# A change to a kernel

A Trainium2 kernel in Tile for eight cores.

## The inputs

From the reference program:

~~~python
kernel_name = 'mk_decoder_preln_d1_seqx_r4_b7de1d'
~~~

The reference program's inputs, by name, type and shape, before any split over the cores:

~~~text
x: bfloat16 [2, 512, 1024]
ctx_4096: bfloat16 [2, 1024, 1024]
L0_attn_W_in: bfloat16 [4096, 1024]
L0_attn_conv_w: bfloat16 [2048, 4]
L0_attn_conv_b: bfloat16 [2048]
L0_attn_Wx: bfloat16 [96, 2048]
L0_attn_dt_ln_w: bfloat16 [64]
L0_attn_b_ln_w: bfloat16 [16]
L0_attn_c_ln_w: bfloat16 [16]
L0_attn_Wdt: bfloat16 [2048, 64]
L0_attn_dt_bias: bfloat16 [2048]
L0_attn_A: bfloat16 [2048, 16]
L0_attn_D_param: bfloat16 [2048]
L0_attn_W_out: bfloat16 [1024, 2048]
L0_xattn_x1_scale: bfloat16 [1]
L0_xattn_x1_zp: bfloat16 [1]
L0_xattn_x2_scale: bfloat16 [1]
L0_xattn_x2_zp: bfloat16 [1]
L0_ffn_w_gate: bfloat16 [2752, 1024]
L0_ffn_w_up: bfloat16 [2752, 1024]
L0_ffn_w_down: bfloat16 [1024, 2752]
~~~

## The kernel

This version passes the check below.

~~~python
from contextlib import ExitStack
import concourse.bass as bass
import concourse.tile as tile
from concourse import mybir
from concourse.replica_groups import PhysicalAddress, logical_to_physical_core_id
from concourse.kernels.custom_comms.operand import get_peer_info
from concourse.dve_ops import TENSOR_TENSOR_REDUCE_ADD_MAX
BF = mybir.dt.bfloat16
F16 = mybir.dt.float16
F32 = mybir.dt.float32
U8 = mybir.dt.uint8
ALU = mybir.AluOpType
ACT = mybir.ActivationFunctionType
AX = mybir.AxisListType
ALL = [list(range(8))]
MAGIC = 1536.0
def input_shard_spec():
    q4 = ("core_b", "hbm")
    all8 = ("core_a", "core_b", "hbm")
    return {
        "x": ("core_a", None, None),
        "ctx_4096": ("core_a", None, None),
        "L0_attn_conv_w": (q4, None),
        "L0_attn_conv_b": (q4,),
        "L0_attn_Wx": (None, q4),
        "L0_attn_Wdt": (q4, None),
        "L0_attn_dt_bias": (q4,),
        "L0_attn_A": (q4, None),
        "L0_attn_D_param": (q4,),
        "L0_attn_W_out": (all8, None),
        "L0_ffn_w_gate": (all8, None),
        "L0_ffn_w_up": (all8, None),
        "L0_ffn_w_down": (all8, None),
    }
def peers(arm):
    rank = arm.logical % 8
    chip = [PhysicalAddress.from_phys(logical_to_physical_core_id(arm.logical - rank + r, arm.node_id_4), node_id=arm.node_id_4)
            for r in range(8)]
    return rank, chip, lambda a, b: get_peer_info(chip[a], chip[b]).peer_dma_mask
def to_rank0(tc, cc, sem, dst, src):
    for arm in tc.SwitchCoreId([mybir.EngineType.Pool], n=128):
        rank, chip, mask = peers(arm)
        cc.remote_dma(dst[:, rank], src, remote_sem=sem, pid=chip[0].pnc, routing_id=chip[0].rid, dma_engine_mask=mask(rank, 0))
        if rank == 0:
            cc.wait_inc(sem, sum(bin(mask(r, 0)).count("1") for r in range(8)), acquire=[dst])
def to_batch(tc, cc, sem, dst, src):
    for arm in tc.SwitchCoreId([mybir.EngineType.Pool], n=128):
        rank, chip, mask = peers(arm)
        group = range(rank - rank % 4, rank - rank % 4 + 4)
        for i in range(4):
            to = rank - rank % 4 + (rank + 1 + i) % 4
            cc.remote_dma(dst[:, rank % 4], src, remote_sem=sem, pid=chip[to].pnc, routing_id=chip[to].rid, dma_engine_mask=mask(rank, to))
        cc.wait_inc(sem, sum(bin(mask(r, rank)).count("1") for r in group), acquire=[dst])
def kernel(tc: tile.TileContext, ins: dict, outs: list) -> None:
    nc = tc.nc
    V, S, G, T = nc.vector, nc.scalar, nc.gpsimd, nc.tensor
    out = outs[0]
    pid = nc.partition_id()
    q = pid % 4
    b4 = (pid // 4) * 4
    es = ExitStack()
    P = es.enter_context(tc.sbuf_pool(name="P", bufs=1))
    X_es, O_es, SC_es, PRE_es = ExitStack(), ExitStack(), ExitStack(), ExitStack()
    XP = X_es.enter_context(tc.sbuf_pool(name="XP", bufs=1, side="right"))
    DR = es.enter_context(tc.tile_pool(name="DR", bufs=1, space=bass.MemoryType.DRAM))
    psY = es.enter_context(tc.psum_pool(name="psY", bufs=2))
    psT = es.enter_context(tc.psum_pool(name="psT", bufs=2))
    PSA_es, PSB_es = ExitStack(), ExitStack()
    psa = [PSA_es.enter_context(tc.psum_pool(name="psA", bufs=4))]
    def bank(shape=(128, 512), dt=F32):
        return psa[0].tile(list(shape), dt, name="bank")
    def ybank():
        return psY.tile([128, 512], F32, name="ybank")
    def tbank(dt=BF):
        return psT.tile([128, 1024], dt, name="tbank")
    def bcast(stream, dst, src, pattern="R p f -> S p R f", kind="repeat"):
        with tc.collective(replica_groups=ALL, shared_outs=[dst], sems=1, stream=stream) as cc:
            inc = cc.remote_dma_broadcast_einops(dst, src, remote_sem=cc.sems[0], **{kind: pattern})
            cc.wait_inc(cc.sems[0], inc, acquire=[dst])
    ident = P.tile([128, 128], BF, name="ident")
    ident16 = P.tile([128, 128], F16, name="ident16")
    ones = P.tile([128, 128], BF, name="ones")
    mhalf = P.tile([128, 8], F32, name="mhalf")
    nmagic = P.tile([128, 1], F32, name="nmagic")
    pmagic = P.tile([128, 1], F32, name="pmagic")
    qs_b = P.tile([128, 4], BF, name="qs_b")
    qs = P.tile([128, 4], F32, name="qs")
    qinv = P.tile([128, 4], F32, name="qinv")
    nzp = P.tile([128, 2], F32, name="nzp")
    s12 = P.tile([128, 1], F32, name="s12")
    s11 = P.tile([128, 1], F32, name="s11")
    A_sb = P.tile([128, 4, 16], F32, name="A_sb")
    vecs = P.tile([128, 12], F32, name="vecs")
    diagD = P.tile([128, 4, 128], BF, name="diagD")
    wdtT = P.tile([64, 4, 128], BF, name="wdtT")
    dtT = P.tile([64, 512], BF, name="dtT")
    bcn = P.tile([128, 4, 32], BF, name="bcn")
    CT = P.tile([16, 512], BF, name="CT")
    u = P.tile([128, 4, 512], BF, name="u")
    gate = P.tile([128, 4, 512], BF, name="gate")
    xo = P.tile([128, 1024], BF, name="xo")
    yrecv = [P.tile([128, 8, 128], BF, name=f"yrecv{c}") for c in range(4)]
    ys = [P.tile([128, 2, 512], BF, name=f"ys{i}") for i in range(2)]
    snds = {}
    def new_snd(tag):
        snds[tag] = P.tile([128, 2816], BF, name="snd_" + tag, tag="snd", bufs=2)
    ctxq = XP.tile([128, 8, 1024], BF, name="ctxq")
    V.memset(ones[:], 1.0)
    V.memset(mhalf[:], -0.5)
    for y in ys:
        V.memset(y[:], 0.0)
    V.memset(nmagic[:], -MAGIC)
    V.memset(pmagic[:], MAGIC)
    G.affine_select(out=ident[:], in_=ones[:], compare_op=ALU.is_equal, fill=0.0, base=0,
                    pattern=[[-1, 128]], channel_multiplier=1)
    S.preload_act_table_set("silu_and_others")
    PE_E, ACT_E, DVE_E, POOL_E, SP_E = (mybir.EngineType.PE, mybir.EngineType.Activation, mybir.EngineType.DVE,
                                        mybir.EngineType.Pool, mybir.EngineType.SP)
    def keep_warm(n, ps=None):
        ps = bank()[:] if ps is None else ps
        for _ in range(n):
            m = T.matmul(ps.rearrange("p (a t) -> p a t", a=4), ones[:], ones[:].unsqueeze(1).to_broadcast([128, 4, 128]), start=True, stop=True)
        return m
    RW_es, P2_es = ExitStack(), ExitStack()
    RW = RW_es.enter_context(tc.sbuf_pool(name="RW", bufs=1, side="right"))
    raw_g = RW.tile([128, 3, 1024], BF, name="raw_g", tag="gd", bufs=1)
    raw_u = RW.tile([128, 3, 1024], BF, name="raw_u")
    R2 = P2_es.enter_context(tc.sbuf_pool(name="PRE2", bufs=1, side="right"))
    xT = R2.tile([128, 8, 512], BF, name="xT")
    wTg = R2.tile([128, 4, 8, 128], BF, name="wTg")
    raw_o = R2.tile([128, 2048], BF, name="raw_o")
    craw67 = [R2.tile([128, 1024], BF, name=f"craw{k}") for k in (6, 7)]
    R = PRE_es.enter_context(tc.sbuf_pool(name="PRE", bufs=1))
    x_sb = R.tile([128, 4, 1024], BF, name="x_sb")
    xns = [R.tile([128, 1024], BF, name=f"xn{i}") for i in range(4)]
    dconv = R.tile([128, 2, 4, 128], BF, name="dconv")
    up = [R.tile([128, 516], BF, name=f"up{c}") for c in range(4)]
    wi = [R.tile([128, 1024], BF, name=f"wi{c}") for c in range(8)]
    wT = [R.tile([128, 8, 128], BF, name=f"wT{c}") for c in range(4)]
    craw = [R.tile([128, 1024], BF, name=f"craw{k}") for k in range(6)] + craw67
    acc = [R.tile([128, 512], F32, name=f"acc{c}") for c in range(2)]
    ms_all = tc.manual_schedule(engines={PE_E, ACT_E, DVE_E, POOL_E, SP_E})
    ms_all.__enter__()
    x, W_in, ctx = ins["x"], ins["L0_attn_W_in"], ins["ctx_4096"]
    def load_x(j):
        nc.sync.dma_start(out=x_sb[:, j, :], in_=x[0, j * 128:(j + 1) * 128, :])
    def load_wi(c):
        row = (c // 4) * 2048 + (c % 4) * 128
        nc.sync.dma_start(out=wi[c][:], in_=W_in[bass.ds(q * 512 + row, 128), :])
    def load_ctx(k):
        nc.sync.dma_start(out=craw[k][:], in_=ctx[0, k * 128:(k + 1) * 128, :])
    def load_gu(raw, nm):
        nc.sync.dma_start(out=raw[:, 0:2, :], in_=ins[nm][0:256, :].rearrange("(i p) k -> p i k", p=128))
        nc.sync.dma_start(out=raw[0:88, 2, :], in_=ins[nm][256:344, :])
    cw_b = R.tile([128, 4, 4], BF, name="cw_b")
    vec_b = R.tile([12, 128], BF, name="vec_b")
    wx_b = R.tile([96, 512], BF, name="wx_b")
    wdt_b = R.tile([128, 4, 64], BF, name="wdt_b")
    A_b = R.tile([128, 4, 16], BF, name="A_b")
    bcw_b = R.tile([128, 32], BF, name="bcw_b")
    dtw_b = R.tile([64, 1], BF, name="dtw_b")
    for j in range(3):
        load_x(j)
    load_wi(0)
    load_x(3)
    for c in range(1, 4):
        load_wi(c)
    nc.gpsimd.dma_start(out=cw_b[:], in_=ins["L0_attn_conv_w"].ap().rearrange("(c p) k -> p c k", p=128))
    nc.gpsimd.dma_start(out=vec_b[0:4, :], in_=ins["L0_attn_conv_b"].ap().rearrange("(c p) -> c p", p=128))
    nc.gpsimd.dma_start(out=vec_b[4:8, :], in_=ins["L0_attn_dt_bias"].ap().rearrange("(c p) -> c p", p=128))
    nc.gpsimd.dma_start(out=vec_b[8:12, :], in_=ins["L0_attn_D_param"].ap().rearrange("(c p) -> c p", p=128))
    for i, nm in enumerate(("x1_scale", "x1_zp", "x2_scale", "x2_zp")):
        nc.sync.dma_start(out=qs_b[:, i:i + 1], in_=ins["L0_xattn_" + nm][:].partition_broadcast(128))
    nc.sync.dma_start(out=wx_b[:], in_=ins["L0_attn_Wx"][:, :])
    load_ctx(0)
    load_gu(raw_g, "L0_ffn_w_gate")
    load_ctx(1)
    load_ctx(2)
    load_gu(raw_u, "L0_ffn_w_up")
    for c in range(4, 8):
        load_wi(c)
    load_ctx(3)
    load_ctx(4)
    nc.sync.dma_start(out=wdt_b[:], in_=ins["L0_attn_Wdt"].ap().rearrange("(c p) r -> p c r", p=128))
    nc.sync.dma_start(out=dtw_b[:], in_=ins["L0_attn_dt_ln_w"].ap().rearrange("(r o) -> r o", o=1))
    nc.sync.dma_start(out=bcw_b[:, 0:16], in_=ins["L0_attn_b_ln_w"][:].partition_broadcast(128))
    nc.sync.dma_start(out=bcw_b[:, 16:32], in_=ins["L0_attn_c_ln_w"][:].partition_broadcast(128))
    nc.sync.dma_start(out=A_b[:], in_=ins["L0_attn_A"].ap().rearrange("(c p) n -> p c n", p=128))
    load_ctx(5)
    def pow_rs(mv, pool, tag, s2=None):
        ve = pool.tile([128, 1], F32, name="ve" + tag)
        if s2 is None:
            V.tensor_scalar(ve[:], mv[:, 1:2], 1e-5, None, op0=ALU.add)
        else:
            V.tensor_scalar(ve[:], mv[:, 1:2], 1e-5, s2, op0=ALU.add, op1=ALU.mult)
        rs = pool.tile([128, 1], F32, name="rs" + tag)
        G.tensor_tensor(rs[:], ve[:], mhalf[:, 0:1], op=ALU.pow)
        return rs
    lst = [R.tile([128, 2, 6], F32, name=f"stx{j}") for j in range(4)]
    lmv = [R.tile([128, 2], F32, name=f"mvx{j}") for j in range(4)]
    lrs = [None] * 4
    a1 = R.tile([128, 4], F32, name="a1")
    def bn(j, i):
        V.bn_stats(lst[j][:, i, :], x_sb[:, j, i * 512:(i + 1) * 512])
    def fin(j):
        V.bn_aggr(lmv[j][:], lst[j][:])
        lrs[j] = pow_rs(lmv[j], R, f"x{j}")
    def norm_x(j):
        if j == 2:
            V.tensor_scalar(xns[j][:], x_sb[:, j, :], a1[:, 1:2], lrs[j][:], op0=ALU.add, op1=ALU.mult)
        else:
            V.tensor_scalar(xns[j][:], x_sb[:, j, :], lmv[j][:, 0:1], lrs[j][:], op0=ALU.subtract, op1=ALU.mult)
    def t_x(j, eng):
        pt = psY.tile([128, 1024], BF, name="ybank")
        for k in range(8):
            T.transpose(pt[:, k * 128:(k + 1) * 128], xns[j][:, k * 128:(k + 1) * 128], ident[:])
        return lambda: eng(xT[:, :, j * 128:(j + 1) * 128], pt[:].rearrange("p (k t) -> p k t", k=8))
    def t_wi(c, eng):
        pt = tbank()
        for k in range(8):
            T.transpose(pt[:, k * 128:(k + 1) * 128], wi[c][:, k * 128:(k + 1) * 128], ident[:])
        dst = wT[c][:] if c < 4 else wTg[:, c - 4, :, :]
        return lambda: eng(dst.rearrange("p k t -> p (k t)"), pt[:])
    pin = {}
    def inproj(c, hf):
        if hf == 0:
            pin[c] = bank()
        for k in range(8):
            T.matmul(pin[c][:, hf * 256:(hf + 1) * 256], wT[c][:, k, :], xT[:, k, hf * 256:(hf + 1) * 256],
                     start=(k == 0), stop=(k == 7))
    def evac_up(c, a=0, b=512):
        S.copy(up[c][:, 4 + a:4 + b], pin[c][:, a:b])
    def conv_s(c, a):
        S.activation(acc[c][:, a:a + 256], up[c][:, 1 + a:257 + a], ACT.Copy, scale=cw[:, c, 0:1])
    def conv_v(c, a, k):
        o = acc[c][:, a:a + 256]
        V.scalar_tensor_tensor(o, up[c][:, 1 + k + a:257 + k + a], cw[:, c, k:k + 1], o, op0=ALU.mult, op1=ALU.add)
    def absmax(am, i, p, w):
        V.tensor_reduce(am[0:w, i:i + 1], p, axis=AX.X, op=ALU.max, apply_absolute_value=True)
    def scale_fin(am, n, w, tag):
        if n > 1:
            V.tensor_reduce(am[0:w, n:n + 1], am[0:w, 0:n], axis=AX.X, op=ALU.max)
        a = am[0:w, n:n + 1] if n > 1 else am[0:w, 0:1]
        sw = RW.tile([128, 1], F32, name="sw" + tag)
        V.tensor_scalar(sw[0:w, :], a, 1.0 / 127.0, 1e-8, op0=ALU.mult, op1=ALU.max)
        iw = RW.tile([128, 1], F32, name="iw" + tag)
        V.reciprocal(iw[0:w, :], sw[0:w, :])
        return sw, iw
    GU = ((0, 128), (128, 128), (256, 88))
    DCH = ((0, 1024), (1024, 2048), (2048, 2752))
    am_g = [RW.tile([128, 1], F32, name=f"amg{i}") for i in range(3)]
    am_u = [RW.tile([128, 1], F32, name=f"amu{i}") for i in range(3)]
    am_d = RW.tile([128, 8], F32, name="amd")
    scales = {}
    def absmax_gu(raw, am, i):
        absmax(am[i], 0, raw[0:GU[i][1], i, :], GU[i][1])
    t16 = {}
    am_at = (0, 4, 2)
    am_h = RW.tile([128, 6], F32, name="amh")
    def amu_half(i):
        V.tensor_reduce(am_h[:, i:i + 1], raw_u[:, i // 2, i % 2 * 512:i % 2 * 512 + 512], axis=AX.X, op=ALU.max,
                        apply_absolute_value=True)
    def amu2_half(i):
        V.tensor_reduce(am_h[0:88, 2 + i:3 + i], raw_u[0:88, 2, i * 512:i * 512 + 512], axis=AX.X, op=ALU.max,
                        apply_absolute_value=True)
    def amu1_half(i):
        V.tensor_reduce(am_h[:, 4 + i:5 + i], raw_u[:, 1, i * 512:i * 512 + 512], axis=AX.X, op=ALU.max,
                        apply_absolute_value=True)
    for c in range(4):
        V.memset(up[c][:, 0:4], 0.0)
    keep_warm(12)
    S.activation(xns[2][:], x_sb[:, 2, :], ACT.Copy, accum_out=a1[:, 0:1])
    bn(0, 0)
    bn(0, 1)
    fin(0)
    bn(1, 0)
    bn(1, 1)
    V.tensor_scalar(a1[:, 1:2], a1[:, 0:1], -1.0 / 1024, None, op0=ALU.mult)
    fin(1)
    cw = R.tile([128, 2, 4], F32, name="cw")
    V.tensor_copy(cw[:], cw_b[:, 0:2, :])
    S.activation(xns[2][:], x_sb[:, 2, :], ACT.Square, bias=a1[:, 1:2], accum_out=a1[:, 2:3])
    norm_x(0)
    norm_x(1)
    V.tensor_scalar(a1[:, 3:4], a1[:, 2:3], 1.0 / 1024, 1e-5, op0=ALU.mult, op1=ALU.add)
    lrs[2] = R.tile([128, 1], F32, name="rsx2")
    G.tensor_tensor(lrs[2][:], a1[:, 3:4], mhalf[:, 0:1], op=ALU.pow)
    t_wi(0, S.copy)()
    keep_warm(3)
    t_x(0, V.tensor_copy)()
    t_wi(1, S.copy)()
    t_x(1, V.tensor_copy)()
    t_wi(2, S.copy)()
    norm_x(2)
    bn(3, 0)
    bn(3, 1)
    fin(3)
    G.affine_select(out=dconv[:], in_=cw_b[:, 2:4, :].unsqueeze(3).to_broadcast([128, 2, 4, 128]),
                    compare_op=ALU.is_equal, fill=0.0, base=0, pattern=[[0, 2], [0, 4], [-1, 128]], channel_multiplier=1)
    inproj(0, 0)
    evac_up(0, 0, 256)
    conv_s(0, 0)
    ex2 = t_x(2, S.copy)
    V.tensor_copy(qs[:], qs_b[:])
    V.reciprocal(qinv[:], qs[:])
    ex2()
    norm_x(3)
    V.tensor_scalar(nzp[:, 0:1], qs[:, 1:2], -1.0, None, op0=ALU.mult)
    V.tensor_scalar(nzp[:, 1:2], qs[:, 3:4], -1.0, None, op0=ALU.mult)
    t_wi(3, S.copy)()
    inproj(1, 0)
    evac_up(1, 0, 256)
    conv_s(1, 0)
    wxT = R.tile([128, 4, 96], BF, name="wxT")
    pt = tbank()
    T.transpose(pt[:, 0:12], vec_b[:], ident[0:12, 0:12])
    for c in range(4):
        T.transpose(pt[:, 128 + c * 96:128 + (c + 1) * 96], wx_b[:, c * 128:(c + 1) * 128], ident[0:96, 0:96])
    S.copy(wxT[:].rearrange("p c t -> p (c t)"), pt[:, 128:512])
    def silu_u(c, a, b, src):
        S.activation(u[:, c, a:b], src[:, a:b], ACT.Silu, bias=vecs[:, c:c + 1])
    inproj(2, 0)
    conv_v(0, 0, 1)
    absmax_gu(raw_g, am_g, 0)
    V.tensor_copy(vecs[:], pt[:, 0:12])
    conv_v(0, 0, 2)
    t_x(3, S.copy)()
    conv_v(0, 0, 3)
    for k in (1, 2, 3):
        conv_v(1, 0, k)
    inproj(3, 0)
    inproj(0, 1)
    silu_u(0, 0, 256, acc[0][:])
    evac_up(0, 256, 512)
    conv_s(0, 256)
    inproj(1, 1)
    evac_up(1, 256, 512)
    conv_s(1, 256)
    silu_u(1, 0, 256, acc[1][:])
    V.tensor_mul(s12[:], qs[:, 0:1], qs[:, 2:3])
    V.tensor_mul(s11[:], qs[:, 0:1], qs[:, 0:1])
    is12 = P.tile([128, 1], F32, name="is12")
    V.reciprocal(is12[:], s12[:])
    def ctx_quant(k, both=True):
        q8 = R.tile([128, 1024], U8, name="q8c", bufs=2)
        G.tensor_scalar(q8[:], craw[k][:], qinv[:, 2:3], qs[:, 3:4], op0=ALU.mult, op1=ALU.add)
        def finish():
            G.tensor_scalar(ctxq[:, k, :], q8[:], 1.0, nzp[:, 1:2], op0=ALU.mult, op1=ALU.add)
        if both:
            finish()
        return finish
    def conv_pe(c):
        pc = ybank()
        for k in range(4):
            T.matmul(pc[:], dconv[:, c - 2, k, :], up[c][:, 1 + k:513 + k], start=(k == 0), stop=(k == 3))
        return pc
    def quant_g(i, stage):
        r0, w = GU[i]
        if stage == 0:
            scales["g", i] = scale_fin(am_g[i], 1, w, f"g{i}")
            return
        sw, iw = scales["g", i]
        if stage == 1:
            t16[i] = R.tile([128, 1024], F16, name="t16", bufs=2)
            V.tensor_scalar(t16[i][0:w, :], raw_g[0:w, i, :], iw[0:w, :], MAGIC, op0=ALU.mult, op1=ALU.add)
        else:
            V.tensor_scalar(raw_g[0:w, i, :], t16[i][0:w, :], MAGIC, sw[0:w, :], op0=ALU.subtract, op1=ALU.mult)
    absmax_gu(raw_g, am_g, 1)
    for c, k in ((0, 1), (0, 2), (0, 3), (1, 1), (1, 2), (1, 3)):
        conv_v(c, 256, k)
    ctx_quant(0)
    G.affine_select(out=diagD[:], in_=vecs[:, 8:12].unsqueeze(2).to_broadcast([128, 4, 128]),
                    compare_op=ALU.is_equal, fill=0.0, base=0, pattern=[[0, 4], [-1, 128]], channel_multiplier=1)
    for k in range(1, 4):
        ctx_quant(k)
    inproj(2, 1)
    evac_up(2)
    inproj(3, 1)
    evac_up(3)
    pc2 = conv_pe(2)
    pc3 = conv_pe(3)
    silu_u(0, 256, 512, acc[0][:])
    silu_u(2, 0, 512, pc2[:])
    silu_u(1, 256, 512, acc[1][:])
    silu_u(3, 0, 512, pc3[:])
    for i in range(2):
        amu_half(i)
    absmax_gu(raw_g, am_g, 2)
    pw = bank()
    def pw_mm(i, c):
        for j in range(4):
            T.matmul(pw[:, j * 96:(j + 1) * 96], u[:, c, j * 128:(j + 1) * 128], wxT[:, c, :],
                     start=(i == 0 and j == 0), stop=(i == 3 and j == 3))
    pw_mm(0, 0)
    eg = t_wi(4, S.copy)
    pw_mm(1, 2)
    pw_mm(2, 1)
    pw_mm(3, 3)
    eg()
    part = R.tile([128, 384], BF, name="part")
    V.tensor_copy(part[:], pw[:, 0:384])
    recv = R.tile([128, 4, 384], BF, name="recv")
    with tc.collective(replica_groups=ALL, shared_outs=[recv[:]], sems=1, stream="ssm") as cc:
        to_batch(tc, cc, cc.sems[0], recv[:], part[:])
    ctx_quant(4)
    finish_5 = ctx_quant(5, False)
    def gate_mm(c, ps, k0=0, k1=8):
        for k in range(k0, k1):
            T.matmul(ps[:], wTg[:, c, k, :], xT[:, k, :], start=(k == 0), stop=(k == 7))
    def gate_silu(c, ps):
        return S.activation(gate[:, c, :], ps[:], ACT.Silu)
    pg0 = bank()
    e5 = t_wi(5, S.copy)
    e5()
    e6 = t_wi(6, S.copy)
    gate_mm(0, pg0, 0, 4)
    e6()
    t_wi(7, S.copy)()
    py = [ybank(), None, None, None]
    T.matmul(py[0][:], diagD[:, 0, :], u[:, 0, :], start=True, stop=False)
    quant_g(0, 0)
    quant_g(1, 0)
    for i in range(2):
        quant_g(i, 1)
    nmsw = R.tile([128, 2], F32, name="nmsw")
    V.tensor_scalar(nmsw[:, 0:1], scales["g", 0][0][:], -MAGIC, None, op0=ALU.mult)
    quant_g(1, 2)
    amu1_half(0)
    amu1_half(1)
    amu2_half(0)
    def u_scales():
        for i in range(3):
            w = GU[i][1]
            V.tensor_tensor(am_u[i][0:w, :], am_h[0:w, am_at[i]:am_at[i] + 1], am_h[0:w, am_at[i] + 1:am_at[i] + 2], op=ALU.max)
        for i in range(3):
            scales["u", i] = scale_fin(am_u[i], 1, GU[i][1], f"u{i}")
    def dequant_g(i):
        S.activation(raw_g[:, i, :], t16[i][:], ACT.Identity, bias=nmsw[:, i:i + 1], scale=scales["g", i][0][:])
    bcw = R2.tile([128, 32], F32, name="bcw")
    dtw = R.tile([64, 1], F32, name="dtw")
    V.tensor_copy(dtw[:], dtw_b[:])
    pss = bank()
    for r in range(4):
        T.matmul(pss[:, 0:384], ident[:], recv[:, r, :],
                 start=(r == 0), stop=(r == 3))
    pt = tbank()
    for c in range(4):
        T.transpose(pt[0:64, c * 128:(c + 1) * 128], wdt_b[:, c, :], ident[:])
    gate_mm(0, pg0, 4, 8)
    keep_warm(6)
    pss3 = pss[:, 0:384].rearrange("p (j f) -> p j f", j=4)
    sq = R2.tile([128, 4, 96], F32, name="sq")
    S.activation(sq[:].rearrange("p j f -> p (j f)"), pss[:, 0:384], ACT.Square)
    dequant_g(0)
    gate_silu(0, pg0)
    ms = R2.tile([128, 12], F32, name="ms")
    V.tensor_reduce(ms[:, 0:4], sq[:, :, 0:64], axis=AX.X, op=ALU.add)
    V.tensor_scalar(ms[:, 0:4], ms[:, 0:4], 1.0 / 64, 1e-6, op0=ALU.mult, op1=ALU.add)
    rss = R2.tile([128, 12], F32, name="rss")
    G.tensor_tensor(rss[:, 0:4], ms[:, 0:4], mhalf[:, 0:4], op=ALU.pow)
    V.tensor_reduce(ms[:, 4:12].rearrange("p (j h) -> p j h", j=4),
                    sq[:, :, 64:96].rearrange("p j (h n) -> p j h n", h=2), axis=AX.X, op=ALU.add)
    V.tensor_scalar(ms[:, 4:12], ms[:, 4:12], 1.0 / 16, 1e-6, op0=ALU.mult, op1=ALU.add)
    G.tensor_tensor(rss[:, 4:12], ms[:, 4:12], mhalf[:], op=ALU.pow)
    finish_5()
    V.tensor_scalar(wdtT[:].rearrange("p c t -> p (c t)"), pt[0:64, 0:512], dtw[:], None, op0=ALU.mult)
    quant_g(2, 0)
    V.tensor_copy(bcw[:], bcw_b[:])
    V.tensor_copy(ident16[:], ident[:])
    V.tensor_copy(A_sb[:], A_b[:])
    dtn = R2.tile([128, 4, 64], BF, name="dtn")
    V.tensor_tensor(dtn[:], pss3[:, :, 0:64], rss[:, 0:4].unsqueeze(2).to_broadcast([128, 4, 64]), op=ALU.mult)
    ptd = tbank()
    for j in range(4):
        T.transpose(ptd[0:64, j * 128:(j + 1) * 128], dtn[:, j, :], ident[:])
    keep_warm(2)
    quant_g(2, 1)
    V.tensor_copy(dtT[:], ptd[0:64, 0:512])
    quant_g(2, 2)
    PRE_es.close()
    WG = es.enter_context(tc.sbuf_pool(name="WG", bufs=1, reuse_waits="tile"))
    SC = SC_es.enter_context(tc.sbuf_pool(name="SC", bufs=1, reuse_waits="tile"))
    dB = SC.tile([128, 4, 16, 128], BF, name="dB")
    dl = [SC.tile([128, 512], F32, name=f"dl{c}") for c in range(4)]
    duT = [SC.tile([128, 4, 128], BF, name=f"duT{c}") for c in range(4)]
    Cb = SC.tile([128, 16, 512], BF, name="Cb")
    wg = WG.tile([128, 8, 8 * 344], BF, name="wg")
    def delta_mm(c, ps):
        T.matmul(ps[:], wdtT[:, c, :], dtT[:], start=True, stop=True)
        return ps
    def softplus(c, ps):
        S.activation(dl[c][:], ps[:], ACT.Softplus, bias=vecs[:, 4 + c:5 + c])
    def make_du(c, eng):
        du = u[:, 0, :]
        eng.tensor_tensor(du, dl[c][:], u[:, c, :], op=ALU.mult)
        return du
    def trans_du(c, du):
        pt = tbank()
        for j in range(4):
            T.transpose(pt[:, j * 128:(j + 1) * 128], du[:, j * 128:(j + 1) * 128], ident[:])
        return duT[c][:].rearrange("p j d -> p (j d)"), pt[:, 0:512]
    S.preload_act_table_set("softplus")
    softplus(0, delta_mm(0, psT.tile([128, 512], F32, name="tbank")))
    S.preload_act_table_set("exp_and_others")
    sc = R2.tile([128, 4, 2, 16], F32, name="sc")
    V.tensor_tensor(sc[:], rss[:, 4:12].rearrange("p (j h) -> p j h", j=4).unsqueeze(3).to_broadcast([128, 4, 2, 16]),
                    bcw[:].rearrange("p (h n) -> p h n", h=2).unsqueeze(1).to_broadcast([128, 4, 2, 16]), op=ALU.mult)
    V.tensor_tensor(bcn[:], pss3[:, :, 64:96], sc[:].rearrange("p j h n -> p j (h n)"), op=ALU.mult)
    ptc = tbank()
    for j in range(4):
        T.transpose(ptc[0:16, j * 128:(j + 1) * 128], bcn[:, j, 16:32], ident[:])
    def make_dB(n):
        G.affine_select(out=dB[:, :, n, :], in_=bcn[:, :, n:n + 1].to_broadcast([128, 4, 128]),
                        compare_op=ALU.is_equal, fill=0.0, base=0, pattern=[[0, 4], [-1, 128]], channel_multiplier=1)
    def dve_dB(n):
        V.tensor_tensor(dB[:, :, n, :], ident[:].unsqueeze(1).to_broadcast([128, 4, 128]),
                        bcn[:, :, n:n + 1].to_broadcast([128, 4, 128]), op=ALU.mult)
    dAs = [SC.tile([128, 2, 512], F32, name=f"dA{i}") for i in range(3)]
    for dA in dAs:
        G.memset(dA[:, :, 0:1], 0.0)
    for n in range(0, 9):
        make_dB(n)
    du0 = gate[:, 3, :]
    ptu = [tbank(), bank((128, 1024), BF)]
    for i, p in enumerate(ptu):
        k = 0
        V.tensor_tensor(du0[:, i * 256:(i + 1) * 256], dl[0][:, i * 256:(i + 1) * 256], u[:, 0, i * 256:(i + 1) * 256], op=ALU.mult)
        for j in (2 * i, 2 * i + 1):
            T.transpose(p[:, k + j % 2 * 128:k + (j % 2 + 1) * 128], du0[:, j * 128:(j + 1) * 128], ident[:])
    keep_warm(2, ybank()[:])
    V.tensor_copy(CT[:], ptc[0:16, 0:512])
    for i, p in enumerate(ptu):
        V.tensor_copy(duT[0][:, 2 * i:2 * i + 2, :].rearrange("p j d -> p (j d)"), p[:, 0:256])
    amu2_half(1)
    cdram = DR.tile([16, 512], BF, name="cdram")
    nc.sync.dma_start(out=cdram[:], in_=CT[:])
    for n0, n1 in ((0, 2), (2, 4), (4, 8), (8, 12), (12, 16)):
        nc.sync.dma_start(out=Cb[:, n0:n1, :], in_=cdram[n0:n1, :].partition_broadcast(128))
    nc.sync.dma_start(out=raw_o[:], in_=ins["L0_attn_W_out"][:, :])
    load_ctx(6)
    load_ctx(7)
    nc.sync.dma_start(out=xo[:], in_=x[0, bass.ds(q * 128, 128), :])
    ms_all.__exit__(None, None, None)
    hs = {}
    def step(c, n):
        apart = (c, n) == (0, 0)
        pbs, dA = [], [dAs[(c * 16 + n) // 2 % 3]] * 2
        if apart:
            dA[1] = dAs[2]
        h = SC.tile([128, 2, 512], BF, name=f"h{c}_{n}", tag="h", bufs=4)
        for k in range(2):
            if k == 0 or apart:
                pb = psB.tile([128, 2, 512], F32, name="pb")
                if (c, n) not in ((0, 0), (3, 12), (3, 14)):
                    for a in range(2):
                        T.matmul(pb[:, a, 0:256].rearrange("p (a t) -> p a t", a=2), ident[:], ones[:].unsqueeze(1).to_broadcast([128, 2, 128]), start=True, stop=True)
            pbs.append(pb)
            for j in range(4):
                T.matmul(pb[:, k, j * 128:(j + 1) * 128], duT[c][:, j, :], dB[:, j, n + k, :], start=True, stop=True)
            S.activation(dA[k][:, k, 1:512], dl[c][:, 1:512], ACT.Exp, scale=A_sb[:, c, n + k:n + k + 1])
            hs[c, n + k] = h, k
        if n == 0 and c:
            py[c] = ybank()
            T.matmul(py[c][:], diagD[:, c, :], u[:, c, :], start=True, stop=False)
        return pbs, dA, h
    def scan(pbs, dA, h, k=None):
        f = lambda t: t[:].rearrange("p a t -> p (a t)") if k is None else t[:, k, :]
        V.tensor_tensor_scan(f(h), f(dA[k or 0]), f(pbs[k or 0]), 0.0, op0=ALU.mult, op1=ALU.add)
    def times_c(c, n, eng, two=False):
        h, k = hs[c, n]
        h = h[:] if two else h[:, k, :]
        eng.tensor_tensor(h, h, Cb[:, n:n + 2, :] if two else Cb[:, n, :], op=ALU.mult)
    def add_y(c, n):
        h, k = hs[c, n]
        T.matmul(py[c][:], ident[:], h[:, k, :], start=False, stop=(n == 15))
    def finish_c(c):
        y = ys[c % 2]
        yv = y[:, bass.ds(pid // 4, 1), :].rearrange("p a t -> p (a t)")
        if c:
            last_y = V.scalar_tensor_tensor(yv, py[c][:], 0.5, gate[:, c, :], op0=ALU.mult, op1=ALU.mult)
        else:
            last_y = V.tensor_tensor(yv, py[c][:], gate[:, c, :], op=ALU.mult)
        return last_y
    def send_y(c):
        bcast("y", yrecv[c][:], ys[c % 2][:].rearrange("p a (s t) -> p (a s) t", s=4), "R p S f -> S p R f", "rearrange")
    gps = {}
    def gate_part(c, k0):
        if k0 == 0:
            gps[c] = ybank()
        gate_mm(c, gps[c], k0, k0 + 2)
    th = [R2.tile([128, 512], BF, name=f"th{i}") for i in range(2)]
    def gate_tanh(c):
        S.activation(th[c % 2][:], gps[c][:], ACT.Tanh, scale=0.5)
    def gate_fin(c):
        V.scalar_tensor_tensor(gate[:, c, :], th[c % 2][:], 1.0, gps[c][:], op0=ALU.add, op1=ALU.mult)
    dps = {}
    def deltas():
        for c in (1, 2):
            dps[c] = delta_mm(c, psT.tile([128, 512], F32, name="tbank"))
        dps[3] = delta_mm(3, ybank())
    def visit():
        S.preload_act_table_set("softplus")
        for c in range(1, 4):
            softplus(c, dps[c])
        S.preload_act_table_set("exp_and_others")
    q8w = RW.tile([128, 1024], mybir.dt.int8, name="q8w")
    raw_d = []
    def quant1(raw, w, kk, key):
        S.activation(q8w[0:w, 0:kk], raw, ACT.Copy, scale=scales[key][1][0:w, :])
    def quant2(raw, w, kk, key):
        S.activation(raw, q8w[0:w, 0:kk], ACT.Copy, scale=scales[key][0][0:w, :])
    def trans_gu(raw, tag, i):
        if i == 0:
            new_snd(tag)
        r0, w = GU[i]
        pt = tbank()
        for k in range(8):
            T.transpose(pt[:, k * 128:k * 128 + w], raw[0:w, i, k * 128:(k + 1) * 128], ident[0:w, 0:w])
        sv = snds[tag][:, 0:2752].rearrange("p (k o) -> p k o", k=8)
        return lambda: S.copy(sv[:, :, r0:r0 + w], pt[:].rearrange("p (k o) -> p k o", k=8)[:, :, 0:w])
    def trans_o(k0):
        if k0 == 0:
            new_snd("o")
        pt = tbank()
        for k in range(8):
            T.transpose(pt[:, k * 128:(k + 1) * 128], raw_o[:, (k0 + k) * 128:(k0 + k + 1) * 128], ident[:])
        return lambda: S.copy(snds["o"][:, k0 * 128:(k0 + 8) * 128], pt[:])
    q8r = R2.tile([128, 1024], U8, name="q8r")
    def ctx_a(k):
        S.activation(q8r[:], craw[k][:], ACT.Identity, bias=qs[:, 3:4], scale=qinv[:, 2:3])
    def ctx_b(k):
        S.activation(ctxq[:, k, :], q8r[:], ACT.Identity, bias=nzp[:, 1:2])
    def load_d():
        raw_d.append(RW.tile([128, 3072], BF, name="raw_d", tag="gd", bufs=1))
        nc.sync.dma_start(out=raw_d[0][:, 0:2752], in_=ins["L0_ffn_w_down"][:, :])
    def trans_d(k0):
        if k0 == 0:
            new_snd("d")
            G.memset(snds["d"][64:128, 21 * 128:22 * 128], 0.0)
        sd = snds["d"]
        pt = tbank()
        nk = min(8, 22 - k0)
        for k in range(nk):
            w = min(128, 2752 - (k0 + k) * 128)
            T.transpose(pt[0:w, k * 128:(k + 1) * 128], raw_d[0][:, (k0 + k) * 128:(k0 + k) * 128 + w], ident[:])
        if k0 + nk == 22:
            def evac():
                S.copy(sd[:, k0 * 128:21 * 128], pt[:, 0:(nk - 1) * 128])
                S.copy(sd[0:64, 21 * 128:22 * 128], pt[0:64, (nk - 1) * 128:nk * 128])
            return evac
        else:
            S.copy(sd[:, k0 * 128:(k0 + nk) * 128], pt[:, 0:nk * 128])
    holder = {}
    def open_out():
        P2_es.close()
        O = O_es.enter_context(tc.sbuf_pool(name="O", bufs=1, side="right", reuse_waits="tile"))
        holder["wout"] = O.tile([128, 8, 16, 128], BF, name="wout")
    def send_wout():
        wout_f = holder["wout"][:].rearrange("p r k o -> p r (k o)")
        if True:
            bcast("wo", wout_f, snds["o"][:, 0:2048])
    def send_wg():
        if True:
            bcast("wg", wg[:], snds["g"][:, 0:2752])
    po = []
    PO = ((0, 512), (512, 768), (768, 1024))
    def open_po():
        i = len(po)
        po.append((psY if i == 2 else psT).tile([128, 512], F32, name="ybank" if i == 2 else "tbank"))
        a, b = PO[i]
        T.matmul(po[i][:, 0:b - a], ident[:], xo[:, a:b], start=True, stop=False)
    def out_proj(c, i):
        a, b = PO[i]
        for s in range(4):
            T.matmul(po[i][:, 0:b - a].rearrange("p (r o) -> p r o", o=128),
                     yrecv[c][:, bass.ds(b4 + s, 1), :].rearrange("p a t -> p (a t)"),
                     holder["wout"][:, a // 128:b // 128, s * 4 + c, :], start=False, stop=(c == 3 and s == 3))
    dus = {}
    def du_a(c):
        dus[c] = make_du(c, G)
    def du_b(c):
        (V.tensor_copy if c == 1 else S.copy)(*tds[c])
    tds = {}
    def du_t(c):
        tds[c] = trans_du(c, dus[c])
    later = {}
    def put(key, f):
        later[key] = f()
    def run(key):
        later.pop(key)()
    acts = {}
    def at(c, n, f, *a):
        acts.setdefault((c, n), []).append(lambda: f(*a))
    def quant_u(i, f):
        w = GU[i][1]
        f(raw_u[0:w, i, :], w, 1024, ("u", i))
    at(0, 8, u_scales)
    at(0, 6, deltas)
    at(0, 8, visit)
    at(0, 9, du_a, 1)
    at(0, 13, du_t, 1)
    at(0, 15, du_b, 1)
    for g, k in ((1, 1), (2, 10), (3, 25)):
        for i in range(4):
            at(*divmod(k + min(i, 2), 16), gate_part, g, 2 * i)
        at(*divmod(k + 3, 16), gate_tanh, g)
        at(*divmod(k + 4, 16), gate_fin, g)
    for i in range(3):
        at(0, 10 + 2 * i, put, f"g{i}", lambda i=i: trans_gu(raw_g, "g", i))
        at(*divmod(12 + 2 * i, 16), run, f"g{i}")
    at(1, 2, send_wg)
    at(1, 3, du_a, 2)
    at(1, 9, du_t, 2)
    at(1, 14, du_b, 2)
    for i in range(2):
        at(1, 3 + 2 * i, put, f"o{i}", lambda i=i: trans_o(8 * i))
        at(1, 5 + 2 * i, run, f"o{i}")
    at(1, 6, ctx_a, 6)
    at(1, 9, ctx_b, 6)
    at(1, 11, ctx_a, 7)
    at(1, 13, ctx_b, 7)
    at(2, 1, du_a, 3)
    at(2, 7, du_t, 3)
    at(2, 13, du_b, 3)
    at(2, 2, open_out)
    at(2, 4, send_wout)
    for i in range(3):
        k = 34 + 5 * i
        at(*divmod(k, 16), quant_u, i, quant1)
        at(*divmod(k + 2, 16), quant_u, i, quant2)
        at(*divmod(k + 5, 16), put, f"u{i}", lambda i=i: trans_gu(raw_u, "u", i))
        at(*divmod(k + 8, 16), run, f"u{i}")
    for n in (4, 5, 9):
        at(3, n, open_po)
    at(1, 10, load_d)
    for c, ns in enumerate(((7, 9, 10), (8, 11, 12), (13, 14, 15))):
        for i in range(3):
            at(3, ns[i], out_proj, c, i)
    for n in range(9, 16):
        at(0, n - 6, make_dB, n)
    on_dve = {(0, 3), (0, 5), (3, 13), (3, 15)}
    LAG = 6
    PSA_es.close()
    psB = PSB_es.enter_context(tc.psum_pool(name="psB", bufs=2))
    waiting = []
    def dve_c():
        while waiting:
            times_c(*waiting.pop(0), V)
    with tc.manual_schedule(engines={PE_E, ACT_E, DVE_E, POOL_E}):
        for i in range(0, 64, 2):
            c, n = divmod(i, 16)
            t = step(c, n)
            for k in range(2):
                for f in acts.get((c, n + k), ()):
                    f()
            singles = i in (0, 62)
            pool_c = [k for k in range(2) if (c, n + k) not in on_dve]
            if singles:
                for k in range(2):
                    scan(*t, k)
                    if k in pool_c:
                        times_c(c, n + k, G)
                    dve_c()
                    if k not in pool_c:
                        waiting.append((c, n + k))
            else:
                scan(*t)
                if len(pool_c) == 2:
                    times_c(c, n, G, two=True)
                else:
                    for k in pool_c:
                        times_c(c, n + k, G)
                dve_c()
                waiting += [(c, n + k) for k in range(2) if k not in pool_c]
            for k in range(2):
                if i + k >= LAG:
                    add_y(*divmod(i + k - LAG, 16))
            if n == 4 and 0 < c < 4:
                finish_c(c - 1)
            if 0 < c < 4 and n == (0, 14, 14, 6)[c]:
                send_y(c - 1)
        dve_c()
        pw = psB.tile([128, 2, 512], F32, name="pb")
        for i in range(64, 64 + LAG):
            add_y(*divmod(i - LAG, 16))
            if i < 66:
                keep_warm(1, pw[:, 0, :])
        last_y = finish_c(3)
        send_y(3)
        keep_warm(7, pw[:, 0, :])
        S.preload_act_table_set("silu_and_others")
    PSB_es.close()
    psa[0] = es.enter_context(tc.psum_pool(name="psA2", bufs=4))
    SC_es.close()
    ms_post = tc.manual_schedule(engines={PE_E, ACT_E, DVE_E, POOL_E})
    ms_post.__enter__()
    def amd(i):
        absmax(am_d, i, raw_d[0][:, DCH[i][0]:DCH[i][1]], 128)
    with tc.issue_after(last_y.ins):
        for i in range(3):
            amd(i)
    for i in range(3):
        out_proj(3, i)
    keep_warm(12)
    WU = es.enter_context(tc.sbuf_pool(name="WU", bufs=1, reuse_waits="tile"))
    wu = WU.tile([128, 8, 2752], BF, name="wu", offset=0)
    bcast("wu", wu[:], snds["u"][:, 0:2752])
    Q = es.enter_context(tc.sbuf_pool(name="Q", bufs=1, reuse_waits="tile"))
    x1 = Q.tile([128, 1024], F32, name="x1")
    st = Q.tile([128, 3, 6], F32, name="st2")
    for i, p in enumerate((po[0][:], po[1][:, 0:256], po[2][:, 0:256])):
        V.bn_stats(st[:, i, :], p)
    mv = Q.tile([128, 2], F32, name="mv2")
    V.bn_aggr(mv[:], st[:])
    rs = pow_rs(mv, Q, "2", s11[:])
    nb2 = Q.tile([128, 2], F32, name="nb2")
    V.tensor_scalar(nb2[:, 1:2], mv[:, 0:1], -1.0, None, op0=ALU.mult)
    V.tensor_reduce(am_d[:, 3:4], am_d[:, 0:3], axis=AX.X, op=ALU.max)
    scales["d"] = scale_fin(am_d[:, 3:4], 1, 128, "d")
    V.tensor_scalar(nb2[:, 0:1], nb2[:, 1:2], rs[:], qs[:, 1:2], op0=ALU.mult, op1=ALU.add)
    xq8 = Q.tile([128, 1024], U8, name="xq8")
    xq = Q.tile([128, 1024], BF, name="xq", tag="xi")
    xqT = Q.tile([128, 1024], BF, name="xqT", tag="xT")
    def transposes(src, k0, n, dt, idt, pt):
        for k in range(n):
            T.transpose(pt[:, k * 128:(k + 1) * 128], src[:, (k0 + k) * 128:(k0 + k + 1) * 128], idt[:])
        return pt[:, 0:n * 128]
    def transpose_xq(a, b):
        return transposes(xq, a // 128, (b - a) // 128, BF, ident, bank((128, 1024), BF))
    def quant_xq(eng, a, b):
        src = po[max(a // 256 - 1, 0)][:, a % 512 if a < 512 else 0:][:, 0:b - a]
        if eng is V:
            V.tensor_scalar(xq8[:, a:b], src, rs[:], nb2[:, 0:1], op0=ALU.mult, op1=ALU.add)
            V.tensor_scalar(xq[:, a:b], xq8[:, a:b], qs[:, 1:2], None, op0=ALU.subtract)
        else:
            S.activation(xq8[:, a:b], src, ACT.Identity, bias=nb2[:, 0:1], scale=rs[:])
            S.activation(xq[:, a:b], xq8[:, a:b], ACT.Identity, bias=nzp[:, 0:1])
    pts = {}
    quarters = ((V, 0, 256), (S, 512, 768), (V, 256, 512), (S, 768, 1024))
    for eng, a, b in quarters:
        quant_xq(eng, a, b)
        if a < 768:
            pts[a] = transpose_xq(a, b)
    def evac_xq(eng, a, b):
        (V.tensor_copy if eng is V else S.copy)(xqT[:, a:b], pts[a])
    for i in range(3):
        evac_xq(*quarters[i])
    q8d = Q.tile([128, 1024], mybir.dt.int8, name="q8d")
    for a, b in DCH:
        G.tensor_scalar(q8d[:, 0:b - a], raw_d[0][:, a:b], scales["d"][1][:], 0.0, op0=ALU.mult, op1=ALU.add)
        G.tensor_scalar(raw_d[0][:, a:b], q8d[:, 0:b - a], scales["d"][0][:], 0.0, op0=ALU.mult, op1=ALU.add)
    def evac_magic(eng, dst, src):
        if eng is V:
            V.tensor_scalar(dst, src, MAGIC, None, op0=ALU.subtract)
        else:
            S.activation(dst, src, ACT.Identity, bias=nmagic[:])
    xx = Q.tile([128, 1028], F32, name="x2")
    junk = Q.tile([128, 256], F32, name="junk")
    halves = (xx[:, 0:512], xx[:, 512:1024])
    mm = Q.tile([128, 16], F32, name="mm")
    st = Q.tile([128, 21], F32, name="st3")
    for i in range(3):
        G.memset(st[:, 3 * i:3 * i + 1], 256.0)
    parts = ((0, 256), (256, 512), (512, 768), (768, 896), (896, 1024))
    xh = [halves[a // 512][:, a % 512:a % 512 + b - a] for a, b in parts]
    def add_x1(i, ps):
        a, b = parts[i]
        V.custom_op(TENSOR_TENSOR_REDUCE_ADD_MAX, out=xh[i], in0=ps[:, 0:b - a], in1=x1[:, a:b], s0=-3.0e38, s1=s12[:],
                    accum_out=mm[:, 8 + i:9 + i])
    def min_x2(i):
        V.tensor_reduce(xx[:, 1024 + i:1025 + i], xh[i], axis=AX.X, op=ALU.min)
    def act_stats(i):
        S.activation(junk[:], xh[i], ACT.Identity, scale=1.0 / 256, accum_out=st[:, 3 * i + 1:3 * i + 2])
        S.activation(junk[:], xh[i], ACT.Square, scale=-1.0, bias=st[:, 3 * i + 1:3 * i + 2], accum_out=st[:, 3 * i + 2:3 * i + 3])
    for i, (a, b) in enumerate(parts):
        ps = psY.tile([128, 512], F32, name="ybank") if i == 0 else bank()
        for j, k in enumerate((0, 1, 4, 5, 2, 3, 6, 7)):
            T.matmul(ps[:, 0:b - a], xqT[:, k * 128:(k + 1) * 128], ctxq[:, k, a:b], start=(j == 0), stop=(j == 7))
            if (i, j) == (0, 1):
                pts[768] = transpose_xq(768, 1024)
                evac_xq(*quarters[3])
                for (u0, u1), p in zip(PO, po):
                    S.activation(x1[:, u0:u1], p[:, 0:u1 - u0], ACT.Copy, scale=is12[:])
        add_x1(i, ps)
        if i < 3:
            act_stats(i)
            min_x2(i)
    for i in (3, 4):
        V.bn_stats(st[:, 6 * i - 9:6 * i - 3], xh[i])
    for k0 in (0, 8):
        trans_d(k0)
    late_d = trans_d(16)
    keep_warm(4)
    mv = Q.tile([128, 2], F32, name="mv3")
    V.bn_aggr(mv[:], st[:])
    V.tensor_reduce(mm[:, 3:4], mm[:, 8:13], axis=AX.X, op=ALU.max)
    ve = Q.tile([128, 1], F32, name="ve3")
    V.tensor_scalar(ve[:], mv[:, 1:2], 1e-5, 1e-16, op0=ALU.add, op1=ALU.mult)
    rs8 = Q.tile([128, 1], F32, name="rs3")
    G.tensor_tensor(rs8[:], ve[:], mhalf[:, 0:1], op=ALU.pow)
    V.tensor_tensor(mm[:, 5:6], mv[:, 0:1], mm[:, 3:4], op=ALU.subtract)
    c3 = Q.tile([128, 4], F32, name="c3")
    V.tensor_scalar(c3[:, 0:1], mv[:, 0:1], -1.0, None, op0=ALU.mult)
    V.tensor_scalar(mm[:, 5:6], mm[:, 5:6], -1e-30, None, op0=ALU.min)
    V.tensor_reduce(mm[:, 4:5], xx[:, 768:1027], axis=AX.X, op=ALU.min)
    O_es.close()
    RW_es.close()
    X_es.close()
    O2 = es.enter_context(tc.sbuf_pool(name="O2", bufs=1, side="right", reuse_waits="tile"))
    wd = O2.tile([128, 8, 22 * 128], BF, name="wd")
    V.tensor_scalar(mm[:, 6:7], mm[:, 4:5], mv[:, 0:1], mm[:, 5:6], op0=ALU.subtract, op1=ALU.min)
    ix = Q.tile([128, 1], F32, name="ix3")
    V.reciprocal(ix[:], mm[:, 6:7])
    a3 = Q.tile([128, 2], F32, name="a3")
    V.scalar_tensor_tensor(a3[:, 0:1], ix[:], -127.0, rs8[:], op0=ALU.mult, op1=ALU.min)
    V.tensor_scalar(a3[:, 1:2], c3[:, 0:1], a3[:, 0:1], MAGIC, op0=ALU.mult, op1=ALU.add)
    x16 = Q.tile([128, 1024], F16, name="x16")
    xiT = Q.tile([128, 1024], BF, name="xiT", tag="xT")
    x3 = ((V, 0, 256, halves[0][:, 0:256]), (V, 256, 512, halves[0][:, 256:512]), (S, 512, 1024, halves[1]))
    for eng, a, b, src in x3:
        if eng is V:
            V.tensor_scalar(x16[:, a:b], src, a3[:, 0:1], a3[:, 1:2], op0=ALU.mult, op1=ALU.add)
        else:
            S.activation(x16[:, a:b], src, ACT.Identity, bias=a3[:, 1:2], scale=a3[:, 0:1])
    for eng, a, b in ((V, 0, 256), (V, 256, 512), (S, 512, 768), (V, 768, 1024)):
        pt = bank((128, 1024), F16)
        evac_magic(eng, xiT[:, a:b], transposes(x16, a // 128, (b - a) // 128, F16, ident16, pt))
    late_d()
    bcast("wd", wd[:], snds["d"][:])
    sx = Q.tile([128, 1], F32, name="sx3")
    V.tensor_tensor(mm[:, 7:8], mm[:, 6:7], rs8[:], op=ALU.mult)
    V.tensor_scalar(sx[:], mm[:, 7:8], -1e-8 / 127.0, 1e-8, op0=ALU.mult, op1=ALU.max)
    h = O2.tile([128, 2752], BF, name="hh")
    hm = Q.tile([128, 9], F32, name="hm")
    for r in range(8):
        pg = bank()
        for k in range(8):
            T.matmul(pg[:, 0:344], xiT[:, k * 128:(k + 1) * 128], wg[:, r, k * 344:(k + 1) * 344], start=(k == 0), stop=(k == 7))
        sgm = Q.tile([128, 344], F32, name="sgm", bufs=2)
        S.activation(sgm[:], pg[:, 0:344], ACT.Silu, scale=sx[:])
        pieces = ((0, 192), (192, 344)) if r == 7 else ((0, 344),)
        def make_h(a, b):
            pu = bank()
            for k in range(8):
                T.matmul(pu[:, a:b], xiT[:, k * 128:(k + 1) * 128], wu[:, r, k * 344 + a:k * 344 + b], start=(k == 0), stop=(k == 7))
            V.scalar_tensor_tensor(h[:, r * 344 + a:r * 344 + b], pu[:, a:b], sx[:], sgm[:, a:b], op0=ALU.mult, op1=ALU.mult)
        def max_h(i):
            a, b = pieces[i]
            V.tensor_reduce(hm[:, r + i:r + i + 1], h[:, r * 344 + a:r * 344 + b], axis=AX.X, op=ALU.max, apply_absolute_value=True)
        for i, p in enumerate(pieces):
            make_h(*p)
            if i:
                max_h(i - 1)
        max_h(len(pieces) - 1)
    keep_warm(6)
    hmj = Q.tile([128, 9], F32, name="hmj")
    sh = Q.tile([128, 1], F32, name="sx4")
    V.tensor_scalar(hmj[:], hm[:], 1.0 / 127.0, 1e-8, op0=ALU.mult, op1=ALU.max, accum_out=sh[:])
    ih = Q.tile([128, 1], F32, name="ix4")
    V.reciprocal(ih[:], sh[:])
    h16 = O2.tile([128, 2816], F16, name="h16")
    G.memset(h16[:, 2752:2816], MAGIC)
    hT = O2.tile([128, 22 * 128], BF, name="hT")
    o = Q.tile([128, 1024], BF, name="o", tag="xi")
    of = out.rearrange("b t d -> (b t) d").rearrange("(r p) d -> p r d", p=128)
    def quant_h(eng, a, b):
        if eng is V:
            V.tensor_scalar(h16[:, a:b], h[:, a:b], ih[:], MAGIC, op0=ALU.mult, op1=ALU.add)
        else:
            S.activation(h16[:, a:b], h[:, a:b], ACT.Identity, bias=pmagic[:], scale=ih[:])
    HG = ((0, 2), (2, 6), (6, 10), (10, 14), (14, 18), (18, 22))
    def trans_h(i):
        k0, k1 = HG[i]
        p = transposes(h16, k0, k1 - k0, F16, ident16, tbank(F16))
        evac_magic(S if i in (2, 4) else V, hT[:, k0 * 128:k1 * 128], p)
    def down(ps, c0, w, ks):
        r0, n = c0 // 128, w // 128
        for k in ks:
            T.matmul(ps[:, 0:w].rearrange("p (r o) -> p r o", r=n), hT[:, k * 128:(k + 1) * 128],
                     wd[:, r0:r0 + n, k * 128:(k + 1) * 128], start=(k == 0), stop=(k == 21))
    ps0 = bank()
    for eng, a, b in ((V, 0, 256), (S, 1024, 2048), (V, 256, 1024)):
        quant_h(eng, a, b)
    trans_h(0)
    trans_h(1)
    quant_h(V, 2048, 2752)
    for i in range(6):
        down(ps0, 0, 256, range(*HG[i]))
        if i + 2 < 6:
            trans_h(i + 2)
    ms_post.__exit__(None, None, None)
    og = [t.rearrange("p (r o) -> p r o", r=8) for t in (
        u[:].rearrange("p c t -> p (c t)"), gate[:].rearrange("p c t -> p (c t)"), snds["u"][:, 0:2048], snds["d"][:, 0:2048])]
    with tc.collective(replica_groups=ALL, shared_outs=og, sems=5, stream="out") as cc:
        for f, (c0, w) in enumerate(((0, 256), (256, 256), (512, 256), (768, 128), (896, 128))):
            ps = ps0 if f == 0 else bank()
            if f:
                down(ps, c0, w, range(22))
            cs = slice(c0, c0 + w)
            V.scalar_tensor_tensor(o[:, cs], ps[:, 0:w], sh[:], halves[c0 // 512][:, c0 % 512:c0 % 512 + w], op0=ALU.mult, op1=ALU.add)
            oc = og[c0 // 256][:, :, c0 % 256:c0 % 256 + w]
            if f < 4:
                to_rank0(tc, cc, cc.sems[f], oc, o[:, cs])
            else:
                inc = cc.remote_dma_broadcast_einops(oc, o[:, cs], remote_sem=cc.sems[f], repeat="R p f -> S p R f")
                cc.wait_inc(cc.sems[f], inc, acquire=[oc])
            if f < 2:
                nc.scalar.dma_start(out=of[:, :, c0:c0 + w], in_=og[f])
    with tc.manual_schedule(engines={ACT_E}):
        S.copy(mm[:, 0:1], o[:, 1023:1024])
        nc.scalar.dma_start(out=of[:, :, 512:768], in_=og[2])
    nc.sync.dma_start(out=of[:, :, 768:1024], in_=og[3])
    es.close()
~~~

## The check

Each version is built for the chip and then run in the instruction-level simulator with its race detector on. The run must end, and the outputs must be finite and agree with the reference within bounds. A version can fail by a data race, a semaphore race, a deadlock, NaN or inf, wrong values, a read of memory that it has not written, or a refusal by the build. The simulator fills memory that was never written with NaN and refuses most reads of bytes that still belong to an earlier tile. Tile gives a tile its slot at its first write; tiles of one tag take their slots in the order in which the code first writes them, while other ready work may be reordered; a deadlock over slots is found when the kernel is built. The race detector takes semaphore waits and drains, with what follows from them, as order. Queue order serves between TensorE's matmuls and transposes, except in the row-tile case below; on another engine it does not order a compute instruction's write after an earlier compute instruction's read, whatever the distance. It also counts as data races, when nothing orders them, two engines on one PSUM bank and 32-partition quadrant, reads included; two matmuls from different row tiles of one tiling mode into one bank and quadrant; and two Pool instructions in which different Q7 cores both read or both write the same 16 partitions, the cores being counted from each operand's start partition. Most reads of SBUF or PSUM bytes last written under another tensor's name are refused, padding included.

## Change 1, to the kernel above

~~~diff
--- before.py
+++ after.py
@@ -249,7 +249,6 @@
     GU = ((0, 128), (128, 128), (256, 88))
     DCH = ((0, 1024), (1024, 2048), (2048, 2752))
     am_g = [RW.tile([128, 1], F32, name=f"amg{i}") for i in range(3)]
-    am_u = [RW.tile([128, 1], F32, name=f"amu{i}") for i in range(3)]
     am_d = RW.tile([128, 8], F32, name="amd")
     scales = {}
     def absmax_gu(raw, am, i):
@@ -257,6 +256,7 @@
     t16 = {}
     am_at = (0, 4, 2)
     am_h = RW.tile([128, 6], F32, name="amh")
+    G.memset(am_h[:], 0.0)
     def amu_half(i):
         V.tensor_reduce(am_h[:, i:i + 1], raw_u[:, i // 2, i % 2 * 512:i % 2 * 512 + 512], axis=AX.X, op=ALU.max,
                         apply_absolute_value=True)
@@ -428,12 +428,17 @@
     amu1_half(0)
     amu1_half(1)
     amu2_half(0)
-    def u_scales():
-        for i in range(3):
-            w = GU[i][1]
-            V.tensor_tensor(am_u[i][0:w, :], am_h[0:w, am_at[i]:am_at[i] + 1], am_h[0:w, am_at[i] + 1:am_at[i] + 2], op=ALU.max)
-        for i in range(3):
-            scales["u", i] = scale_fin(am_u[i], 1, GU[i][1], f"u{i}")
+    amu = RW.tile([128, 9], F32, name="amu")
+    def u_scales(i):
+        if i == 0:
+            V.tensor_reduce(amu[:, 0:3], am_h[:].rearrange("p (i k) -> p i k", k=2), axis=AX.X, op=ALU.max)
+        elif i == 1:
+            V.tensor_scalar(amu[:, 3:6], amu[:, 0:3], 1.0 / 127.0, 1e-8, op0=ALU.mult, op1=ALU.max)
+        else:
+            V.reciprocal(amu[:, 6:9], amu[:, 3:6])
+            for b in range(3):
+                k = am_at[b] // 2
+                scales["u", b] = (amu[:, 3 + k:4 + k], amu[:, 6 + k:7 + k])
     def dequant_g(i):
         S.activation(raw_g[:, i, :], t16[i][:], ACT.Identity, bias=nmsw[:, i:i + 1], scale=scales["g", i][0][:])
     bcw = R2.tile([128, 32], F32, name="bcw")
@@ -534,7 +539,7 @@
     amu2_half(1)
     cdram = DR.tile([16, 512], BF, name="cdram")
     nc.sync.dma_start(out=cdram[:], in_=CT[:])
-    for n0, n1 in ((0, 2), (2, 4), (4, 8), (8, 12), (12, 16)):
+    for n0, n1 in ((2, 4), (4, 8), (8, 12), (12, 16)):
         nc.sync.dma_start(out=Cb[:, n0:n1, :], in_=cdram[n0:n1, :].partition_broadcast(128))
     nc.sync.dma_start(out=raw_o[:], in_=ins["L0_attn_W_out"][:, :])
     load_ctx(6)
@@ -679,7 +684,7 @@
     def du_a(c):
         dus[c] = make_du(c, G)
     def du_b(c):
-        (V.tensor_copy if c == 1 else S.copy)(*tds[c])
+        S.copy(*tds[c])
     tds = {}
     def du_t(c):
         tds[c] = trans_du(c, dus[c])
@@ -694,7 +699,8 @@
     def quant_u(i, f):
         w = GU[i][1]
         f(raw_u[0:w, i, :], w, 1024, ("u", i))
-    at(0, 8, u_scales)
+    for i in range(3):
+        at(0, 8 + 2 * i, u_scales, i)
     at(0, 6, deltas)
     at(0, 8, visit)
     at(0, 9, du_a, 1)
@@ -738,11 +744,15 @@
             at(3, ns[i], out_proj, c, i)
     for n in range(9, 16):
         at(0, n - 6, make_dB, n)
-    on_dve = {(0, 3), (0, 5), (3, 13), (3, 15)}
+    on_dve = {(3, 13), (3, 15)}
     LAG = 6
     PSA_es.close()
     psB = PSB_es.enter_context(tc.psum_pool(name="psB", bufs=2))
     waiting = []
+    def bc_c(n):
+        pc = psT.tile([128, 512], F32, name="tbank")
+        T.matmul(pc[:], ident[0:16, n:n + 1].to_broadcast([16, 128]), CT[:], start=True, stop=True)
+        S.copy(Cb[:, n, :], pc[:])
     def dve_c():
         while waiting:
             times_c(*waiting.pop(0), V)
@@ -750,6 +760,8 @@
         for i in range(0, 64, 2):
             c, n = divmod(i, 16)
             t = step(c, n)
+            if i < 4:
+                bc_c(i // 2)
             for k in range(2):
                 for f in acts.get((c, n + k), ()):
                     f()
~~~

### Trace

1. Hunks in order.
 a. The three `am_u` tiles go.
 b. `G.memset(am_h[:], 0.0)` is added on Pool, before the `amu_half` family.
 c. A tile `amu` [128, 9] F32 in `RW` replaces the per-block results of `u_scales`. `u_scales(i)` becomes three stages, and `scales["u", b]` now holds slices of `amu`.
 d. The broadcast DMA of `cdram` rows 0 and 1 into `Cb[:, 0:2, :]` is removed.
 e. `du_b` always uses ScalarE.
 f. `u_scales` stages are scheduled at (0,8), (0,10), (0,12).
 g. `on_dve` loses (0,3) and (0,5). `bc_c(n)` is added: a `psT` tile of tag `tbank`, one matmul, one ScalarE copy into `Cb[:, n, :]`.
 h. The main loop calls `bc_c(i // 2)` for `i < 4`.

2. Columns of `am_h`. `amu_half(i)` writes columns 0 and 1 from block 0. `amu2_half(i)` writes 2 and 3 on rows 0:88, and `amu1_half(i)` writes 4 and 5. The view `"p (i k) -> p i k"` with k=2 pairs (0,1), (2,3), (4,5), so `amu[:, 0:3]` holds blocks 0, 2, 1. `am_at = (0, 4, 2)` gives `k = 0, 2, 1`, so block 1 takes column 2 and block 2 takes column 1. The mapping agrees.

3. Are rows 88:128 of columns 2 and 3 written before the full-height reduce? Only the memset writes them, with 0.0. It is traced before every `amu*_half`, and Tile orders the VectorE writes after it. Zero becomes 1e-8 after the max, and the reciprocal is finite. That is sound.

4. Do the stages run before their readers? `quant_u` first runs at `divmod(34, 16)` = (2,2), and stage 2, which fills `scales["u", b]`, runs at (0,12). The last writer of `am_h`, `amu2_half(1)`, is traced before the loop. `scales[key][1][0:w, :]` slices a [128, 1] access pattern to [w, 1], a legal per-partition scale. `amu` lives in `RW`, closed long after. Nothing fails here.

5. Legality of `bc_c`. The stationary operand is `ident[0:16, n:n+1].to_broadcast([16, 128])`, bf16, K=16, with 128 columns at step 0. The moving operand is `CT[:]`, [16, 512] bf16. The output is 512 fp32, exactly one 2 KiB bank. The value is the sum over k of ident[k, n]·CT[k, t], which is CT[n, t] on all 128 partitions, exactly what the DMA gave. The Trainium skill's TensorE page allows weight column steps from -1,023 to 1,024 for fast load, so step 0 lies within. ScalarE reads PSUM and writes bf16 to SBUF, which is legal. `start=True` clears only its own bank.

6. Slots of `tbank`, bufs=2. Before the loop the last three are the tile of `delta_mm(0, ...)`, then `ptc`, then `ptu[0]`. `bc_c(0)` takes over from `ptc`, whose reader is `V.tensor_copy(CT[:], ...)`. `bc_c(1)` takes over from `ptu[0]`, whose reader is the first copy into `duT[0]`. Both readers are traced earlier and need nothing from the loop. `deltas` at (0,6) then needs the slots of `bc_c(0)` and `bc_c(1)`, freed by two ScalarE copies that were traced before it. No cycle over the slots appears.

7. The writers and readers of `Cb` rows 0 to 3. Row 0 is written by `bc_c(0)`, row 1 by `bc_c(1)`, rows 2 and 3 by the DMA pair (2, 4). The readers are in `times_c`, with operand `Cb[:, n, :]` or `Cb[:, n:n + 2, :]`.
 Trip i=0: c=0, n=0. `step(0, 0)` creates h for n=0 and n=1, since `hs[c, n + k]` runs over k=0, 1. Then `bc_c(0 // 2)` = `bc_c(0)` writes row 0 only.

8. Still trip i=0: `singles = i in (0, 62)` is true, and `on_dve` no longer holds anything for c=0, so `pool_c = [0, 1]`. For k=0: `scan(*t, 0)`, then `times_c(0, 0, G)` reading row 0, which is written. For k=1: `scan(*t, 1)`, then `times_c(c, n + k, G)` = `times_c(0, 1, G)`, reading `Cb[:, 1, :]`.
 Which instruction has written row 1 by then? The DMA loop now starts at (2, 4), so no DMA does. `bc_c(1)` belongs to trip i=2 (`2 // 2`), traced after this read.

9. Could a scheduler move the write forward? Tile derives dependencies from program order. At trace time the read of row 1 has no earlier writer, and the later ScalarE copy is recorded as a write after that read. The copy therefore waits for the Pool multiply, which fixes the wrong order. The loop also sits under `tc.manual_schedule`, which covers PE, ACT, DVE and Pool. Every schedule reads first.

10. What do those bytes hold? `Cb` is a tile of `SC`, whose memory follows `WG` in the area that `PRE` freed at `PRE_es.close()`. Row 1 is 1024 bytes per partition, never written under the name `Cb` before the multiply. The bytes are either NaN fill or data of an old `PRE` tile. Either way the read is of memory the kernel did not write. If it were let through, `h` for (0, 1) would be wrong or NaN and go through `add_y(0, 1)` into `py[0]`.

11. Remaining trips. i=2: n=2, `bc_c(1)` writes row 1, and `times_c(0, 2, G, two=True)` reads rows 2 and 3 from the DMA. Later trips read rows 4 to 15, also from the DMA. Row 1 is next read at c=1, n=0, and is valid by then. For i=62, `on_dve` still holds (3,13) and (3,15), so (3,15) goes through `waiting` as before.

12. `du_b` on ScalarE: `tds[1]` is a PSUM source and a bf16 `duT[1]` destination, copied at (0,15) before step (1,0) reads it. It is sound. Dropping (0,3) and (0,5) from `on_dve` makes the pairs (0,2) and (0,4) two-wide Pool multiplies; rows 2 to 5 come from the DMA, so these are sound too.

13. Weighing: the scale rewrite, the PSUM slots and the broadcast matmul hold. The certain fault on every schedule is that `times_c(0, 1, G)` in trip 0 reads `Cb[:, 1, :]` while `bc_c(1)` comes in trip 2. The forecast is a refused or NaN read of unwritten bytes, met at the first C multiply, before any output could be compared.

Verdict before the run: it reads memory that it has not written, or goes out of bounds (chance of passing: 3 in 100).

### Result

The version read memory that it had not written, or went out of bounds.

~~~text
concourse.bass_interp.WorkerFailure: Worker process crashed during simulation: 1 (exit code 1), 2 (exit code 1), 3 (exit code 1), 4 (exit code 1), 5 (exit code 1), 6 (exit code 1), 7 (exit code 1), 8 (exit code 1)
Worker 1 raised RuntimeError: Attempt to read data for sbuf tensor Cb_1347 (id: 135) accessed memory that's potentially conflicting with
- t16_1261 (line 364, id: 113)
(The other workers' errors are in this exception's `raised`, and on stderr.)
~~~

## Trying a fix

Steps 8 to 10 found this. Cb_1347 (id 135) is the tile whose row 1 trip 0 reads before bc_c(1); t16_1261 (id 113, line 364) is the old PRE tile under those bytes. Issuing both broadcasts in trip 0 supplies the write and keeps the matmul path.

~~~diff
--- before.py
+++ after.py
@@ -761,6 +761,7 @@
             c, n = divmod(i, 16)
             t = step(c, n)
-            if i < 4:
-                bc_c(i // 2)
+            if i == 0:
+                for k in range(2):
+                    bc_c(k)
             for k in range(2):
                 for f in acts.get((c, n + k), ()):
~~~

Rows 0 and 1 of Cb are now both written before the first times_c, so both Pool multiplies of trip 0 wait for their ScalarE copies. The two tbank slots last served ptc and ptu[0], whose VectorE readers come before the loop, and deltas at (0,6) finds both copies behind it. The remaining risk is a second fault hidden by the crash: the step-0 weights or the reuse of PRE bytes. No such fault shows in the code. Chance of passing: 88 in 100.

The patched version passed the check.

The pass confirms that moving the write of row 1 into trip 0 removes the refused read, and that no second fault lay behind it in the simulator; the patched version was not run on a chip. The patch cures the fault. It gives up only the later place of row 1's matmul and copy, in trip 2. By the code, both calls could also stand just before the loop (not run). The `amu` and `du_b` hunks were not tested alone.

## Why change 1 failed

The deciding rule, that most reads of bytes still belonging to an earlier tile are refused, is stated in the check; the order of write and read comes from the code. Before the change, one DMA for the pair `(0, 2)` wrote both rows ahead of the loop, and the reads in trip 0 waited for it.

By the code a chip would be harmed too: old bytes would be multiplied into `h` and added into `py[0]` (not run).

The trace in hindsight. Steps 7 and 8 decided it, and they hold.

Step 13 is false in "met at the first C multiply": the first is `times_c(0, 0, G)`, whose row `bc_c(0)` has written; the faulty read is the second, `times_c(0, 1, G)`.

The result settles step 10's alternative of NaN fill or an old `PRE` tile: the bytes belonged to `t16`. Step 10's "memory the kernel did not write" therefore holds only for the name `Cb`: `quant_g` had written `t16` in this same kernel. The patched version leaves the `amu` scales, the `tbank` tiles and the broadcast matmul as the change wrote them, so its pass bears out the conclusions of steps 2 to 6 in the simulator. The trace named no second fault, and none appeared.

To carry over. When a DMA that fills several rows is replaced by per-row writes inside a loop, list for each trip which rows it reads and check that each row's write is traced before that read, above all where one trip handles two rows.
